# A change to a kernel

A Trainium2 kernel in raw Bass. Each change is traced through the code before it is run; then its result is given, and at the end why.

## The inputs

From the reference program:

~~~python
kernel_name = 'mk_conv_preact_d2_conv_nchw256_c097e9'
~~~

The reference program's inputs, by name, type and shape:

~~~text
x: float32 [4, 256, 64, 64]
L0_conv_cfc: float32 [256, 2]
L0_conv_theta_w: float32 [128, 256]
L0_conv_theta_b: float32 [128]
L0_conv_phi_w: float32 [128, 256]
L0_conv_phi_b: float32 [128]
L0_conv_g_w: float32 [128, 256]
L0_conv_g_b: float32 [128]
L0_conv_out_w: float32 [256, 128]
L0_conv_out_b: float32 [256]
L1_conv_w_qkv: float32 [768, 256]
L1_conv_w_out: float32 [256, 256]
L1_conv_b_out: float32 [256]
L1_conv_g: float32 [256]
~~~

## The kernel

This version passes the check below. Parts that the changes do not touch are left out, as marked.

~~~python
from contextlib import ExitStack
import concourse.bass as bass
from concourse import mybir
ALU = mybir.AluOpType
ACT = mybir.ActivationFunctionType
F32 = mybir.dt.float32
F32R = mybir.dt.float32r
AX = mybir.AxisListType
P = 128
N, C, L = 4, 256, 4096
KT = C // P
CH = C // 2
CK = 512
NCK = L // CK
QT = CK // P
NQ = 4
QW = L // NQ
JQ = QW // P
JT = L // P
GROUPS = 32
GC = C // GROUPS
# ... lines 22 to 27 left out
N_PAR = 13
def nonlocal_block(nc, x, par, wth, wph, wg, wout, x1):
    ctx = ExitStack()
    with ctx:
        def sb(name, shape, dt=F32):
            return ctx.enter_context(nc.sbuf_tensor(name, shape, dt))
        def sem(name):
            return ctx.enter_context(nc.semaphore(name))
        probs = sb("probs", [P, QT * NQ, QW])
        phi_h = sb("phi_h", [P, L], F32R)
        phi_l = sb("phi_l", [P, L], F32R)
        gT_h = sb("gT_h", [P, JT, P], F32R)
        gT_l = sb("gT_l", [P, JT, P], F32R)
        xs = sb("xs", [P, KT, L])
        pT_h = sb("pT_h", [P, 4, CK], F32R)
        pT_l = sb("pT_l", [P, 4, CK], F32R)
        th_h = sb("th_h", [P, CK], F32R)
        th_l = sb("th_l", [P, CK], F32R)
# ... lines 46 to 52 stand in the diff
        wph_h = sb("wph_h", [P, KT, CH], F32R)
# ... lines 54 to 60 stand in the diff
        grp = sb("grp", [P, P])
        tick = sb("tick", [P, 3])
        bst = sb("bst", [P, KT, NCK, 6])
        mv = sb("mv", [P, KT, 2])
        me = sb("me", [P, 2, KT])
        gs = sb("gs", [P, 2, KT])
        sm = sb("sm", [P, 12, KT])
        ab = sb("ab", [P, 3, KT])
        mx = sb("mx", [P, QT, NQ])
        nm = sb("nm", [P, QT])
        den = sb("den", [P, 2, QT, NQ])
        dsum = sb("dsum", [P, 2, QT])
        def of_phi(buf, i):
            return buf[:, i * KT * CK:(i + 1) * KT * CK].rearrange("p (k c) -> p k c", k=KT)
        def of_gT(buf, i):
            tiles = KT * QT
            return buf[:, i * tiles:(i + 1) * tiles, :].rearrange("p (k t) q -> p k (t q)", k=KT)
        def of_pT(buf, i):
            return buf[:, KT * i:KT * (i + 1), :]
        s_h = [of_phi(phi_h, 2), of_phi(phi_h, 3), of_phi(phi_l, 2), of_phi(phi_l, 3),
               of_phi(phi_h, 3), of_pT(pT_h, 0), of_pT(pT_h, 1), of_gT(gT_l, 3)]
        s_l = [of_gT(gT_h, 0), of_gT(gT_h, 1), of_gT(gT_l, 2), of_gT(gT_l, 3),
# ... lines 83 to 88 stand in the diff
        w_loaded = sem("w_loaded")
        x_piece = [sem(f"x_piece{i}") for i in range(PIECES)]
        x_loaded = sem("x_loaded")
        sq_loaded = sem("sq_loaded")
        res_loaded = sem("res_loaded")
        res_free = sem("res_free")
        consts = sem("consts")
        const_step = sem("const_step")
        gp_done = sem("gp_done")
        stats = sem("stats")
        step = sem("step")
        root = sem("root")
        ab_ready = sem("ab_ready")
        wh_ready = sem("wh_ready")
        wl_ready = sem("wl_ready")
# ... lines 104 to 110 left out
        g_copied = sem("g_copied")
        phih_ready = sem("phih_ready")
        g_turned = sem("g_turned")
        gTh_ready = sem("gTh_ready")
        gTl_ready = sem("gTl_ready")
        scored = sem("scored")
        a_used = sem("a_used")
        negmax = sem("negmax")
        exped = sem("exped")
        t_ready = sem("t_ready")
        t_used = sem("t_used")
        pTh_ready = sem("pTh_ready")
        th_mm = sem("th_mm")
        thh_ready = sem("thh_ready")
        thl_ready = sem("thl_ready")
# ... lines 126 to 132 stand in the diff
        def a_idx(n, b, t, c):
            return n * A_IMG + NCK + b * A_BLOCK + t * NQ + c
        def a_tail(n, b):
            behind_scores = 0 if isinstance(b, int) and b == NCK - 1 else QT * NQ
            return n * A_IMG + NCK + (b + 1) * A_BLOCK + behind_scores
        def read(uses):
            return uses + 2
        T_STAGE = JT + 1
        T_IMG = NCK * T_STAGE
        T_INV = JT
        assert T_STAGE % 3 == 0
        def t_base(n, b):
            return n * T_IMG + b * T_STAGE
        def used(uses):
            return uses + 3
        def turned(c):
            return psO[:, :] if c % 2 == 0 else psT[:, 1, :]
        def out_tile(k, has_th):
            return psA[:, 1, k * CK:(k + 1) * CK] if has_th else psA[:, k, 0:CK]
        def cell(par, t, q):
            return probs[:, (t * NQ + q) if par == 0 else (q * NQ + t), :]
        x_v = x.rearrange("n (k p) l -> n p k l", p=P)
        x1_v = x1.rearrange("n (k p) l -> n p k l", p=P)
        block = ctx.enter_context(nc.Block())
        @block.sync
        def _(sp):
            for i in range(PIECES):
                cols = slice(i * (L // PIECES), (i + 1) * (L // PIECES))
                sp.dma_start(xs[:, :, cols], x_v[0, :, :, cols]).then_inc(x_piece[i], 16)
# ... lines 162 to 168 stand in the diff
                sp.dma_start(res[:], x_v[n, :, :, bass.ds(b * CK, CK)]).then_inc(res_loaded, 16)
                if has_th:
                    sp.wait_ge(th_mm, n * NCK + b + 2)
                    sp.dma_start(sq[:], x_v[n, :, :, bass.ds((b + 2) * CK, CK)]).then_inc(sq_loaded, 16)
                sp.wait_ge(a_used, read(a_tail(n, b) + 2))
                sp.dma_start(x1_v[n, :, :, bass.ds(b * CK, CK)], res[:]).then_inc(res_free, 16)
            def load_x(n):
                for k in range(KT):
                    sp.dma_start(xs[:, k, :], x_v[n, :, k, :]).then_inc(x_loaded, 16)
            def image(n, last):
                sp.dma_start(sq[:], x_v[n, :, :, 0:CK]).then_inc(sq_loaded, 16)
                sp.wait_ge(th_mm, n * NCK + 1)
                sp.dma_start(sq[:], x_v[n, :, :, CK:2 * CK]).then_inc(sq_loaded, 16)
                sp.wait_ge(phi_mm, (n + 1) * NCK)
                if last:
                    sp.sem_inc(x_loaded, 16 * KT)
                else:
                    load_x(n + 1)
                with sp.Fori(0, (NCK - 2) // 2) as pair:
                    for e in range(2):
                        stage(n, pair * 2 + e, True)
                stage(n, NCK - 2, False)
                stage(n, NCK - 1, False)
            with sp.Fori(0, N - 1) as n:
                image(n, False)
            image(N - 1, True)
            sp.wait_ge(res_free, 16 * (N * NCK + 1))
# ... lines 196 to 202 stand in the diff
            pool.memset(grp[:], 1.0 / GC).then_inc(const_step, 1)
            pool.wait_ge(const_step, 2)
            pool.affine_select(out=ident[:], in_=ident[:], compare_op=ALU.not_equal, fill=1.0, base=0,
                               pattern=[[-1, P]], channel_multiplier=1).then_inc(consts, 1)
            gv = grp[:].rearrange("p (a c) -> p a c", c=GC)
            pool.affine_select(out=gv, in_=gv, compare_op=ALU.is_ge, fill=0.0, base=0,
                               pattern=[[-GC, P // GC], [0, GC]], channel_multiplier=1).then_inc(const_step, 1)
            pool.wait_ge(const_step, 3)
            pool.affine_select(out=gv, in_=gv, compare_op=ALU.is_ge, fill=0.0, base=GC - 1,
                               pattern=[[GC, P // GC], [0, GC]], channel_multiplier=-1).then_inc(consts, 1)
            def carry(i):
                pool.tensor_tensor(tick[:, i:i + 1], ab[:, 0, 0:1], ab[:, 0, 0:1], ALU.add)
            def s_block(n, b):
                pool.wait_ge(sq_loaded, 16 * (n * NCK + b + 1))
                carry(0)
                for k in range(KT):
                    ins = pool.tensor_scalar(sq[:, k, :], sq[:, k, :], ab[:, 0, k:k + 1], ab[:, 1, k:k + 1],
                                             ALU.mult, ALU.add)
                ins.then_inc(sq_ready, 1)
            def s_chunk(n, c):
                cols = slice(c * CK, (c + 1) * CK)
                for k in range(KT):
# ... lines 225 to 230 stand in the diff
                for k in range(KT):
                    ins = pool.tensor_scalar(res[:, k, :], res[:, k, :], ab[:, 2, k:k + 1], ab[:, 1, k:k + 1],
                                             ALU.mult, ALU.add)
# ... lines 234 to 239 stand in the diff
                s_chunk(n, 0)
                s_chunk(n, 1)
            first_chunks(0)
            with pool.Fori(0, N) as n:
                for c in range(2, NCK):
                    s_chunk(n, c)
                    if c == 3:
                        s_block(n, 0)
                s_block(n, 1)
                with pool.Fori(0, (NCK - 2) // 2) as pair:
                    for e in range(2):
                        stage(n, pair * 2 + e, True)
                stage(n, NCK - 2, False)
                stage(n, NCK - 1, False)
                first_chunks(n + 1)
        @block.tensor
        def _(pe):
            pe.wait_ge(consts, 3)
            pe.wait_ge(w_loaded, 80)
            def three_pass(out, lh, ll, rh, rl, start, stop):
                pe.matmul(out, lh, rh, start=start, stop=False)
                pe.matmul(out, ll, rh, start=False, stop=False)
                return pe.matmul(out, lh, rl, start=False, stop=stop)
            def theta(n, b, out):
                pe.wait_ge(sq_ready, n * NCK + b + 1)
                for k in range(KT):
                    ins = pe.matmul(out, wth_s[:, k, :], sq[:, k, :], start=(k == 0), stop=(k == KT - 1))
                ins.then_inc(th_mm, 1)
            def scores(n, b, t, c):
                pe.wait_ge(a_used, read(a_idx(n, b, t, c) - 1))
                for h in range(2):
                    cols = slice(c * QW + h * CK, c * QW + (h + 1) * CK)
                    q = slice(t * P, (t + 1) * P)
                    ins = three_pass(psA[:, c % 2, h * CK:(h + 1) * CK], th_h[:, q], th_l[:, q],
                                     phi_h[:, cols], phi_l[:, cols], True, True)
                ins.then_inc(scored, 1)
            def turn(n, b, e, par, j):
                base = t_base(n, b)
                if j % JQ == 0:
                    pe.wait_ge(exped, (n * NCK + b + 1) * QT * NQ - NQ + j // JQ + 1)
                pe.wait_ge(t_used, used(base + j - 2))
                for t in range(QT):
                    ins = pe.transpose(psT[:, j % 3, t * P:(t + 1) * P],
                                       cell(par, t, j // JQ)[:, (j % JQ) * P:(j % JQ + 1) * P], ident[:])
                ins.then_inc(t_ready, 1)
            def weigh(n, b, j):
                pe.wait_ge(t_used, used(t_base(n, b) + j + 1))
                s = j % 4
                ins = three_pass(psO[:, :], gT_h[:, j, :], gT_l[:, j, :], pT_h[:, s, :], pT_l[:, s, :],
# ... lines 289 to 295 left out
            def stage(n, b, e, par, has_a, has_th):
                base = t_base(n, b)
                for j in range(1, JQ):
                    turn(n, b, e, par, j)
                    if j >= 2:
                        weigh(n, b, j - 2)
                for t in range(QT - 1):
                    for c in range(NQ):
                        if has_a:
                            scores(n, b + 1, t, c)
                        elif (t, c) == (1, 0):
                            group_means(n + 1)
                        for j in range(JQ * (t + 1) + 2 * c, JQ * (t + 1) + 2 * c + 2):
                            turn(n, b, e, par, j)
                            weigh(n, b, j - 2)
                pe.wait_ge(dg_ready, n * NCK + b + 1)
                pe.wait_ge(t_used, used(base + T_INV - 2))
                pe.matmul(psT[:, T_INV % 3, :], ones[:], dg_h[:].rearrange("p t q -> p (t q)"),
                          start=True, stop=False)
                pe.matmul(psT[:, T_INV % 3, :], ones[:], dg_l[:].rearrange("p t q -> p (t q)"),
                          start=False, stop=True).then_inc(t_ready, 1)
                if has_a:
                    scores(n, b + 1, QT - 1, 0)
                weigh(n, b, JT - 2)
                if has_a:
                    scores(n, b + 1, QT - 1, 1)
                    scores(n, b + 1, QT - 1, 2)
                weigh(n, b, JT - 1)
                if has_a:
                    scores(n, b + 1, QT - 1, 3)
                tail = a_tail(n, b)
# ... lines 327 to 341 stand in the diff
            pe.wait_ge(wh_ready, 1)
            pe.wait_ge(wl_ready, 1)
            with pe.Fori(0, N) as n:
                for c in range(NCK + 1):
                    if c == 3:
                        theta(n, 0, psT[:, 0, :])
                    if c < NCK:
                        pe.wait_ge(sh_ready, n * NCK + c + 1)
                        pe.wait_ge(sl_ready, n * NCK + c + 1)
                        pe.wait_ge(a_used, read(n * A_IMG + c - 1))
                        for w_h, w_l, half, done in ((wg_h, wg_l, 1, g_mm), (wph_h, wph_l, 0, phi_mm)):
                            for k in range(KT):
                                ins = three_pass(psA[:, c % 2, half * CK:(half + 1) * CK], w_h[:, k, :], w_l[:, k, :],
                                                 s_h[c][:, k, :], s_l[c][:, k, :], k == 0, k == KT - 1)
                            ins.then_inc(done, 1)
                    if c >= 1:
# ... lines 358 to 360 left out
                        for t in range(QT):
                            ins = pe.transpose(turned(c - 1)[:, t * P:(t + 1) * P],
                                               probs[:, (c - 1) % 2, t * P:(t + 1) * P], ident[:])
# ... lines 364 to 372 left out
                with pe.Fori(0, (NCK - 2) // 2) as pair:
                    for e in range(2):
                        stage(n, pair * 2 + e, 0, e, True, True)
                stage(n, NCK - 2, 0, 0, True, False)
                stage(n, NCK - 1, 1, 1, False, False)
        @block.scalar
        def _(act):
# ... lines 380 to 389 left out
            def s_high(n, c):
                act.wait_ge(s_ready, n * NCK + c + 1)
                act.activation(s_h[c], xs[:, :, c * CK:(c + 1) * CK], ACT.Copy).then_inc(sh_ready, 1)
            def theta_h(n, b, src):
                act.wait_ge(th_mm, n * NCK + b + 1)
                act.activation(th_h[:], src, ACT.Identity,
                               bias=pr[:, C_THB:C_THB + 1]).then_inc(thh_ready, 1)
            def prob_h(n, b, e, j):
                act.wait_ge(t_ready, t_base(n, b) + j + 1)
                act.activation(pT_h[:, j % 4, :], psT[:, j % 3, :], ACT.Copy).then_inc(pTh_ready, 1)
            def stage(n, b, e, par, has_a, has_th):
                for j in range(JQ):
                    prob_h(n, b, e, j)
                    if j % 2 == 0 and j > 0:
                        exp(n, b, par, QT - 1, j // 2)
                for t in range(QT - 1):
                    for c in range(NQ):
                        if has_a and t >= 1:
                            exp(n, b + 1, 1 - par, t - 1, c)
                        for j in range(JQ * (t + 1) + 2 * c, JQ * (t + 1) + 2 * c + 2):
                            prob_h(n, b, e, j)
                        if not has_a and t == 1 and c >= 1:
# ... lines 412 to 422 stand in the diff
            act.wait_ge(w_loaded, 80)
# ... lines 424 to 430 stand in the diff
            s_high(0, 1)
            with act.Fori(0, N) as n:
                for c in range(NCK + 1):
                    if c == 3:
                        theta_h(n, 0, psT[:, 0, :])
                    if c + 2 < NCK:
                        s_high(n, c + 2)
                    if c < NCK:
                        act.wait_ge(g_mm, n * NCK + c + 1)
                        act.activation(probs[:, c % 2, 0:CK], psA[:, c % 2, CK:2 * CK], ACT.Identity,
                                       bias=pr[:, C_GB:C_GB + 1]).then_inc(g_copied, 1)
                        act.wait_ge(phi_mm, n * NCK + c + 1)
                        act.activation(phi_h[:, c * CK:(c + 1) * CK], psA[:, c % 2, 0:CK], ACT.Identity,
                                       bias=pr[:, C_PHB:C_PHB + 1]).then_inc(phih_ready, 1)
                    if c >= 1:
                        act.wait_ge(g_turned, n * NCK + c)
                        act.activation(gT_h[:, (c - 1) * QT:c * QT, :],
                                       turned(c - 1).rearrange("p (t q) -> p t q", t=QT), ACT.Copy).then_inc(gTh_ready, 1)
# ... lines 449 to 453 left out
                with act.Fori(0, (NCK - 2) // 2) as pair:
                    for e in range(2):
                        stage(n, pair * 2 + e, 0, e, True, True)
                stage(n, NCK - 2, 0, 0, True, False)
                stage(n, NCK - 1, 1, 1, False, False)
        @block.vector
        def _(dve):
            tt, ts_ = dve.tensor_tensor, dve.tensor_scalar
# ... lines 462 to 468 left out
            def gate(n, part):
                first = (0, 3, R1, R2, R3)[part]
                count = [first]
# ... lines 472 to 475 left out
                if part == 0:
# ... lines 477 to 482 left out
                    link(tt(sm[:, 0, :], mean, mean, ALU.mult))
                    link(tt(me[:, 1, :], sm[:, 0, :], var, ALU.add))
                elif part == 1:
                    dve.wait_ge(gp_done, n + 1)
                    link(dve.tensor_copy(gs[:].rearrange("p a k -> p (a k)"), psA[:, 0, 0:2 * KT]))
                    link(tt(sm[:, 1, :], gs[:, 0, :], gs[:, 0, :], ALU.mult))
                    link(tt(sm[:, 2, :], gs[:, 1, :], sm[:, 1, :], ALU.subtract))
                    link(ts_(sm[:, 3, :], sm[:, 2, :], EPS_GN, None, ALU.add))
                    assert count[0] == R1
                elif part == 2:
                    dve.wait_ge(root, 3 * n + 1)
                    link(dve.reciprocal(sm[:, 5, :], sm[:, 4, :]))
                    link(tt(sm[:, 0, :], var, sm[:, 5, :], ALU.mult))
                    link(tt(sm[:, 6, :], sm[:, 0, :], sm[:, 5, :], ALU.mult))
                    link(ts_(sm[:, 7, :], sm[:, 6, :], L / (L - 1.0), EPS_STD, ALU.mult, ALU.add))
                    assert count[0] == R2
                elif part == 3:
                    link(tt(sm[:, 0, :], mean, gs[:, 0, :], ALU.subtract))
                    link(tt(sm[:, 1, :], sm[:, 0, :], sm[:, 5, :], ALU.mult))
                    link(tt(sm[:, 2, :], sm[:, 1, :], pr[:, C_CFC0:C_CFC0 + KT], ALU.mult))
                    dve.wait_ge(root, 3 * n + 2)
                    link(tt(sm[:, 6, :], sm[:, 8, :], pr[:, C_CFC1:C_CFC1 + KT], ALU.mult))
                    link(tt(sm[:, 9, :], sm[:, 2, :], sm[:, 6, :], ALU.add))
                    assert count[0] == R3
                else:
# ... lines 508 to 510 left out
                    link(tt(ab[:, 0, :], sm[:, 0, :], sm[:, 5, :], ALU.mult))
                    link(ts_(ab[:, 2, :], ab[:, 0, :], 1.0, None, ALU.add))
                    dve.scalar_tensor_tensor(out=ab[:, 1, :], in0=gs[:, 0, :], scalar=-1.0, in1=ab[:, 0, :],
                                             op0=ALU.mult, op1=ALU.mult).then_inc(ab_ready, 1)
                    assert count[0] == STEPS
            def s_low(n, c):
                dve.wait_ge(sh_ready, n * NCK + c + 1)
                tt(s_l[c], xs[:, :, c * CK:(c + 1) * CK], s_h[c].bitcast(F32),
                   ALU.subtract).then_inc(sl_ready, 1)
            def evac(n, b, par, t, c):
                dve.wait_ge(scored, (n * NCK + b) * QT * NQ + t * NQ + c + 1)
                dve.tensor_scalar(cell(par, t, c), psA[:, c % 2, :], 1.0, None, ALU.mult, ALU.max,
# ... lines 523 to 526 left out
            def low(out, ps, bias, high):
                if bias is None:
                    return dve.tensor_tensor(out, ps, high.bitcast(F32), ALU.subtract)
                return dve.scalar_tensor_tensor(out=out, in0=ps, scalar=bias, in1=high.bitcast(F32),
                                                op0=ALU.add, op1=ALU.subtract)
            def theta_l(n, b, src, done, count):
                dve.wait_ge(thh_ready, n * NCK + b + 1)
                low(th_l[:], src, pr[:, C_THB:C_THB + 1], th_h[:]).then_inc(done, count)
            def prob_l(n, b, e, j):
                dve.wait_ge(pTh_ready, (n * NCK + b) * JT + j + 1)
                low(pT_l[:, j % 4, :], psT[:, j % 3, :], None, pT_h[:, j % 4, :]).then_inc(t_used, 1)
            def inverse_sums(n, b, par):
# ... lines 539 to 543 left out
                for t in range(QT):
                    ins = dve.tensor_scalar(dg_h[:, t, :], ident[:], dsum[:, 1, t:t + 1], None, ALU.mult)
                ins.then_inc(sums, 1)
                dve.wait_ge(sums, (n * NCK + b) * 3 + 3)
                for t in range(QT):
                    ins = dve.scalar_tensor_tensor(out=dg_l[:, t, :], in0=ident[:], scalar=dsum[:, 1, t:t + 1],
                                                   in1=dg_h[:, t, :].bitcast(F32), op0=ALU.mult, op1=ALU.subtract)
                ins.then_inc(dg_ready, 1)
            def stage(n, b, e, par, has_a, has_th):
                for j in range(1, JQ):
                    prob_l(n, b, e, j)
                for t in range(QT - 1):
                    for c in range(NQ):
                        if has_a:
# ... lines 558 to 562 left out
                        if has_a and (t, c) == (1, 1):
                            dve.wait_ge(x_loaded, 16 * KT * (n + 1))
                            channel_stats(b, 0)
                        if has_a and (t, c) == (1, 3):
                            channel_stats(b, 1).then_inc(stats, 1)
                        if not has_a:
                            if (t, c) == (0, 2):
                                chunk_stats(b)
                                gate(n + 1, 0)
                            elif (t, c) == (1, 1):
                                gate(n + 1, 1)
                            elif (t, c) == (1, 2):
                                gate(n + 1, 2)
                            elif (t, c) == (1, 3):
                                gate(n + 1, 3)
                            elif (t, c) == (2, 0):
                                dve.wait_ge(res_ready, n * NCK + b + 1)
                                gate(n + 1, 4)
                            elif t == 2 and c >= 2:
                                s_low(n + 1, c - 2)
                    if has_a:
                        neg_max(n, b + 1, t)
                if has_a:
# ... lines 586 to 593 stand in the diff
                dve.wait_ge(res_ready, n * NCK + b + 1)
                for k in range(KT):
                    if has_th and k == 1:
                        theta_l(n, b + 2, psA[:, 0, 0:CK], a_used, 1)
                    if has_a and k == 1:
                        prob_l(n, b + 1, 1 - e, 0)
                    dve.wait_ge(out_mm, (n * NCK + b) * KT + k + 1)
                    ins = dve.scalar_tensor_tensor(out=res[:, k, :], in0=out_tile(k, has_th),
                                                   scalar=pr[:, C_OUTB + k:C_OUTB + k + 1], in1=res[:, k, :],
                                                   op0=ALU.add, op1=ALU.add)
                    if k == 1 or not has_th:
                        ins.then_inc(a_used, 1)
            dve.wait_ge(consts, 3)
            for c in range(NCK):
                if c % (NCK // PIECES) == 0:
                    dve.wait_ge(x_piece[c // (NCK // PIECES)], 16)
                chunk_stats(c)
            dve.wait_ge(w_loaded, 80)
# ... lines 612 to 617 stand in the diff
            s_low(0, 1)
            with dve.Fori(0, N) as n:
                for c in range(NCK + 1):
                    if c == 3:
                        theta_l(n, 0, psT[:, 0, :], thl_ready, 1)
                    if c + 2 < NCK:
                        s_low(n, c + 2)
                    if c < NCK:
                        dve.wait_ge(phih_ready, n * NCK + c + 1)
                        low(phi_l[:, c * CK:(c + 1) * CK], psA[:, c % 2, 0:CK], pr[:, C_PHB:C_PHB + 1],
                            phi_h[:, c * CK:(c + 1) * CK]).then_inc(a_used, 1)
                    if c >= 1:
                        dve.wait_ge(gTh_ready, n * NCK + c)
                        js = slice((c - 1) * QT, c * QT)
                        low(gT_l[:, js, :], turned(c - 1).rearrange("p (t q) -> p t q", t=QT), None,
# ... lines 633 to 639 left out
                with dve.Fori(0, (NCK - 2) // 2) as pair:
                    for e in range(2):
                        stage(n, pair * 2 + e, 0, e, True, True)
                stage(n, NCK - 2, 0, 0, True, False)
                stage(n, NCK - 1, 1, 1, False, False)
R1, R2, R3, STEPS = 7, 11, 16, 20
def linear_attention_block(nc, x1, par, wqkv, wout, y):
    ctx = ExitStack()
    with ctx:
        def sb(name, shape, dt=F32):
            return ctx.enter_context(nc.sbuf_tensor("l1_" + name, shape, dt))
        def sem(name):
            return ctx.enter_context(nc.semaphore("l1_" + name))
        xb = sb("xb", [P, 2, KT, L])
        kraw = sb("kraw", [P, KT, L])
        vT = sb("vT", [P, JT, C])
# ... lines 656 to 659 left out
        wh = sb("wh", [P, KT, 3 * C], F32R)
        wl = sb("wl", [P, KT, 3 * C], F32R)
        wo = sb("wo", [P, KT, C])
        kT = sb("kT", [P, KT, CK])
        qs = sb("qs", [P, 2, 2, C])
# ... lines 665 to 671 left out
        pr = sb("pr", [P, N_PAR])
# ... lines 673 to 683 left out
        wf = kraw[:, :, 0:3 * C]
        ke = tf
        mT = kraw[:, 0, 0:2 * C].rearrange("p (g o) -> p g o", g=KT)
        cT = kraw[:, 0, 4 * C:5 * C].rearrange("p (g o) -> p g o", g=KT)
# ... lines 688 to 699 left out
        consts = sem("consts")
# ... lines 701 to 748 left out
        def _(sp):
            for i in range(PIECES):
                cols = slice(i * (L // PIECES), (i + 1) * (L // PIECES))
                sp.dma_start(xb[:, 0, :, cols], x1_v[0, :, :, cols]).then_inc(x_piece[i], 16)
            for dst, src in ((wf, wqkv.rearrange("(k p) o -> p k o", p=P)),
                             (wo[:], wout.rearrange("(k p) o -> p k o", p=P)), (pr[:], par[:, :])):
# ... lines 755 to 768 left out
        def _(pool):
            pool.memset(ident[:], 0.0).then_inc(const_step, 1)
            pool.memset(grp[:], 1.0 / GC).then_inc(const_step, 1)
            pool.memset(omean[:], 1.0 / C).then_inc(consts, 1)
            pool.memset(epsc[:], EPS_LN).then_inc(consts, 1)
            pool.memset(cm[:], 0.0).then_inc(consts, 1)
# ... lines 775 to 777 left out
            pool.affine_select(out=ident[:], in_=ident[:], compare_op=ALU.not_equal, fill=1.0, base=0,
                               pattern=[[-1, P]], channel_multiplier=1).then_inc(consts, 1)
            gv = grp[:].rearrange("p (a c) -> p a c", c=GC)
            pool.affine_select(out=gv, in_=gv, compare_op=ALU.is_ge, fill=0.0, base=0,
                               pattern=[[-GC, P // GC], [0, GC]], channel_multiplier=1).then_inc(const_step, 1)
            pool.wait_ge(const_step, 3)
            pool.affine_select(out=gv, in_=gv, compare_op=ALU.is_ge, fill=0.0, base=GC - 1,
                               pattern=[[GC, P // GC], [0, GC]], channel_multiplier=-1).then_inc(consts, 1)
            def t_low(n, c, buf):
                pool.wait_ge(th_ready, n * NCK + c + 1)
                pool.tensor_tensor(t_l[:, buf, :, :], tf[:], t_h[:, buf, :, :].bitcast(F32),
                                   ALU.subtract).then_inc(tl_ready, 1)
            def q_norm(n, c, h):
                pool.wait_ge(q_inv, n * NP + c * 2 + h + 1)
                v = qs[:, h, :, :].rearrange("p t (a d) -> p (t a) d", d=DH)
                pool.tensor_tensor(v, v, rq[:, h, 2, :].unsqueeze(2).to_broadcast([P, 2 * HEADS, DH]),
                                   ALU.mult).then_inc(q_normed, 1)
# ... lines 795 to 816 left out
        def _(pe):
# ... lines 818 to 821 left out
            pe.wait_ge(consts, 5)
            group_means(0)
            pe.wait_ge(w_loaded, 48)
            for k in range(KT):
                ins = pe.matmul(ps[:, 0, 0:1], omean[:], pr[:, C_BOUT + k:C_BOUT + k + 1],
# ... lines 827 to 830 left out
            def qv(n, c, buf, h, first):
                if first:
# ... lines 833 to 835 left out
                for t in range(2):
                    at = slice((2 * h + t) * P, (2 * h + t + 1) * P)
                    for k in range(KT):
                        for i, (a, b) in enumerate(((t_h, wh), (t_l, wh), (t_h, wl))):
                            ins = pe.matmul(ps[:, 2 * h + t, :], a[:, buf, k, at], b[:, k, 0:2 * C],
                                            start=(k == 0 and i == 0), stop=(k == KT - 1 and i == 2))
                ins.then_inc(qv_mm, 1)
            def k_proj(n, c, buf, o, first):
                if first:
# ... lines 845 to 847 left out
                w = slice((4 + o) * P, (5 + o) * P)
# ... lines 849 to 853 left out
            def q_turn(n, c, h, first):
                pe.wait_ge(q_normed, n * NP + c * 2 + h + 1)
                if not first:
# ... lines 857 to 866 left out
            def chunk_qkv(n, c, buf, first, second=False):
                if not first:
                    pe.wait_ge(tl_ready, n * NCK + c + 1)
                    pe.wait_ge(th_ready, n * NCK + c + 1)
                    qv(n, c, buf, 0, first)
                k_proj(n, c, buf, 0, first)
                if not first:
                    q_turn(n, c - 1, 1, second)
                qv(n, c, buf, 1, first)
                k_proj(n, c, buf, 1, first)
                q_turn(n, c, 0, first)
            def k_turn(n, c, o, first):
                pe.wait_ge(k_exped, n * NS + c * KT + o + 1)
                if not first:
# ... lines 881 to 892 left out
            def y_prod(n, c, par, first):
                if not first:
# ... lines 895 to 904 left out
            with pe.Fori(0, N) as n:
# ... lines 906 to 931 left out
                for g in range(KT):
                    ins = pe.matmul(ps[:, 1, g * C:(g + 1) * C], cT[:, g, :], wo[:, g, :], start=True, stop=True)
# ... lines 934 to 946 left out
        def _(act):
            act.wait_ge(w_loaded, 48)
            for k in range(KT):
                act.activation(wh[:, k, 0:C], wf[:, k, 0:C], ACT.Copy)
                act.activation(wh[:, k, C:2 * C], wf[:, k, 2 * C:3 * C], ACT.Copy)
                act.activation(wh[:, k, 2 * C:3 * C], wf[:, k, C:2 * C], ACT.Copy).then_inc(wh_ready, 1)
            act.wait_ge(consts, 5)
            def t_high(n, c, buf):
                act.wait_ge(t_normed, n * NCK + c + 1)
                act.activation(t_h[:, buf, :, :], tf[:], ACT.Copy).then_inc(th_ready, 1)
# ... lines 957 to 959 left out
            def v_copy(n, c, h):
                act.activation(vT[:, bass.ds(c * QT + 2 * h, 2), :], ps[:, 2 * h:2 * h + 2, C:2 * C],
                               ACT.Copy).then_inc(v_copied, 1)
            def q_copy(n, c, h):
                act.wait_ge(q_turned, n * NP + c * 2 + h + 1)
                act.activation(q[:, :, bass.ds(c * CK + h * 2 * P, 2 * P)],
                               ps[:, 6 + h, :].rearrange("p (o t) -> p o t", o=KT), ACT.Copy).then_inc(q_copied, 1)
            def chunk_qkv(n, c, buf, first, more):
                if more and not first:
# ... lines 969 to 971 left out
                if not first:
# ... lines 973 to 980 left out
            def k_exp(n, c, o, first):
                if first:
# ... lines 983 to 992 left out
            def y_copy(n, c, par, first):
                if not first:
# ... lines 995 to 1038 left out
        def _(dve):
            def heads(ap):
                return ap.rearrange("p t (a d) -> p t a d", d=DH)
            def t_norm(n, c, half, first=False):
                if not first:
                    dve.wait_ge(tl_ready, n * NCK + c)
                for k in range(KT):
                    ins = dve.tensor_scalar(tf[:, k, :], xb[:, half, k, chunk(c)], ab[:, 0, k:k + 1],
                                            ab[:, 1, k:k + 1], ALU.mult, ALU.add)
                ins.then_inc(t_normed, 1)
            def q_shift(n, c, h):
                i = n * NP + c * 2 + h
                dve.wait_ge(qv_mm, i + 1)
                src = heads(ps[:, 2 * h:2 * h + 2, 0:C])
                dve.tensor_reduce(rq[:, h, 0, :], src, AX.X, ALU.max).then_inc(q_maxed, 1)
                dve.wait_ge(q_maxed, i + 1)
                dve.tensor_tensor(heads(qs[:, h, :, :]), src,
                                  rq[:, h, 0, :].rearrange("p (t a) -> p t a", t=2).unsqueeze(3)
                                  .to_broadcast([P, 2, HEADS, DH]), ALU.subtract).then_inc(q_shifted, 1)
            def q_sum(n, c, h):
                i = n * NP + c * 2 + h
                dve.wait_ge(q_exped, i + 1)
                dve.tensor_reduce(rq[:, h, 1, :], heads(qs[:, h, :, :]), AX.X, ALU.add).then_inc(q_summed, 1)
                dve.wait_ge(q_summed, i + 1)
                dve.reciprocal(rq[:, h, 2, :], rq[:, h, 1, :]).then_inc(q_inv, 1)
            def k_copy(n, c, o):
                dve.wait_ge(k_mm, n * NS + c * KT + o + 1)
                dve.tensor_scalar(kraw[:, o, chunk(c)], ps[:, 4 + o, :], 1.0, None, ALU.mult, ALU.max,
# ... lines 1067 to 1071 left out
            def kT_copy(n, c, o, first):
                if not first:
# ... lines 1074 to 1076 left out
            def z_and_y(n, c, par, half):
                dve.wait_ge(rstd_ready, n * NCK + c + 1)
                for o in range(KT):
                    ins = tt(yb[:, par, o, :], yb[:, par, o, :], rstd[:, par, :], ALU.mult)
                ins.then_inc(z_ready, 1)
                dve.wait_ge(z_ready, n * NCK + c + 1)
                for o in range(KT):
                    at = xb[:, half, o, chunk(c)]
                    ins = dve.scalar_tensor_tensor(out=at, in0=yb[:, par, o, :], scalar=pr[:, C_LNG + o:C_LNG + o + 1],
                                                   in1=at, op0=ALU.mult, op1=ALU.add)
                ins.then_inc(y_ready, 1)
            tt = dve.tensor_tensor
            mean, var = mv[:, :, 0], mv[:, :, 1]
            class Steps:
                def __init__(self, sem, first, done=0):
                    self.sem, self.first, self.done = sem, first, done
                def __call__(self, ins):
                    self.done += 1
                    ins.then_inc(self.sem, 1)
                    dve.wait_ge(self.sem, self.first + self.done)
            def channel_means(n):
# ... lines 1098 to 1104 left out
                link(tt(sm[:, 0, :], mean, mean, ALU.mult))
                link(tt(me[:, 1, :], sm[:, 0, :], var, ALU.add))
            def norm_columns(n):
# ... lines 1108 to 1110 left out
                link(tt(sm[:, 1, :], gs[:, 0, :], gs[:, 0, :], ALU.mult))
                link(tt(sm[:, 2, :], gs[:, 1, :], sm[:, 1, :], ALU.subtract))
# ... lines 1113 to 1116 left out
                link(dve.scalar_tensor_tensor(out=ab[:, 1, :], in0=gs[:, 0, :], scalar=-1.0, in1=ab[:, 0, :],
                                              op0=ALU.mult, op1=ALU.mult))
# ... lines 1119 to 1132 left out
            dve.wait_ge(consts, 5)
# ... lines 1134 to 1136 left out
            dve.tensor_scalar(bc[:], pr[:, C_BOUT:C_BOUT + KT], bsum[:], None,
                              ALU.subtract).then_inc(bc_ready, 1)
            for k in range(KT):
                dve.wait_ge(wh_ready, k + 1)
                for dst, src in ((0, 0), (C, 2 * C), (2 * C, C)):
                    ins = dve.tensor_tensor(wl[:, k, dst:dst + C], wf[:, k, src:src + C],
                                            wh[:, k, dst:dst + C].bitcast(F32), ALU.subtract)
                ins.then_inc(wl_ready, 1)
            dve.tensor_reduce(wsum[:, 0, :], wo[:], AX.X, ALU.add).then_inc(wo_step, 1)
            dve.wait_ge(wo_step, 1)
            dve.tensor_scalar(wsum[:, 1, :], wsum[:, 0, :], -1.0 / C, None, ALU.mult).then_inc(wo_step, 1)
            dve.wait_ge(wo_step, 2)
            for k in range(KT):
                ins = dve.tensor_scalar(wo[:, k, :], wo[:, k, :], wsum[:, 1, k:k + 1], None, ALU.add)
            ins.then_inc(wo_step, 1)
            t_norm(0, 1, 0)
            q_shift(0, 0, 0)
            with dve.Fori(0, N // 2) as two:
              for half in range(2):
# ... lines 1156 to 1167 stand in the diff
                    chunk_qk(c)
                chunk_qk(NCK - 1, last=True)
                dve.wait_ge(x_loaded[1 - half], two * 16 * KT + 16 * KT)
                for o in range(KT):
                    kT_copy(n, 0, o, True)
                chunk_stats(0, 1 - half)
                with dve.Fori(1, NCK) as c:
                    for o in range(KT):
                        kT_copy(n, c, o, False)
                    chunk_stats(c, 1 - half)
                mlink = Steps(m_step, n * M_STEPS)
                dve.wait_ge(k_exped, (n + 1) * NS)
                mlink(dve.tensor_reduce(kcol[:, 1, :], kst[:, :, 1, :], AX.X, ALU.add))
                mlink(dve.reciprocal(kcol[:, 2, :], kcol[:, 1, :]))
                dve.wait_ge(ctx_mm, (n + 1) * NS)
                for g in range(KT):
                    for a in range(P // DH):
                        r = slice(a * DH, (a + 1) * DH)
                        ins = dve.tensor_scalar(cm[r, g, r], ps[r, 6 + g, r], DH ** -0.5 / L, None, ALU.mult)
                mlink(ins)
                dve.wait_ge(m_mm, 2 * n + 1)
                mlink(dve.tensor_copy(kraw[:, 0, 4 * C:5 * C], ps[:, 0, 0:KT * P]))
                channel_means(n + 1)
                dve.wait_ge(m_mm, 2 * n + 2)
                for g in range(KT):
                    ins = dve.tensor_scalar(mT[:, g, :], ps[:, 1, g * C:(g + 1) * C], kcol[:, 2, g:g + 1], None,
                                            ALU.mult)
# ... lines 1195 to 1205 left out
def program(nc, x, par, wth, wph, wg, wout, wqkv, wo, y):
    x1 = nc.dram_tensor("x1_between", [N, C, L], F32, kind="Internal").ap()
    nonlocal_block(nc, x, par, wth, wph, wg, wout, x1)
    linear_attention_block(nc, x1, par, wqkv, wo, y)
def kernel(**inputs):
# ... lines 1211 to 1216 left out
    par = np.concatenate([columns(a) for a in (
        i["L0_conv_cfc"][:, 0], i["L0_conv_cfc"][:, 1], i["L0_conv_theta_b"], i["L0_conv_phi_b"], i["L0_conv_g_b"],
        i["L0_conv_out_b"], i["L1_conv_b_out"], i["L1_conv_g"])], axis=1)
    arrays = {"x": i["x"].reshape(N, C, L), "par": par, "wth": i["L0_conv_theta_w"].T, "wph": i["L0_conv_phi_w"].T,
              "wg": i["L0_conv_g_w"].T, "wout": i["L0_conv_out_w"].T, "wqkv": i["L1_conv_w_qkv"].T,
# ... lines 1222 to 1227 left out
    args.append(nc.dram_tensor("out_y", [N, C, L], F32, kind="ExternalOutput").ap())
    program(nc, *args)
    r = run_bass_kernel_spmd(nc, [fed], core_ids=[0])
    return r.results[0]["out_y"].reshape(N, C, 64, 64)
~~~

## The check

Each version is built for the chip and then run in the instruction-level simulator with its race detector on. The run must end, and the outputs must be finite and agree with the reference within bounds. A version can fail by a data race, a semaphore race, a deadlock, NaN or inf, wrong values, a read of memory that it has not written, or a refusal by the build. The simulator fills memory that was never written with NaN and refuses most reads of bytes that still belong to an earlier tile.

## Change 1, to the kernel above

~~~diff
--- before.py
+++ after.py
@@ -46,7 +46,8 @@
         sq = sb("sq", [P, KT, CK])
         res = sb("res", [P, KT, CK])
         o_n = sb("o_n", [P, CK])
-        rb = sb("rb", [P, CK])
+        o_h = sb("o_h", [P, CK], F32R)
+        o_l = sb("o_l", [P, CK], F32R)
         dg_h = sb("dg_h", [P, QT, P], F32R)
         dg_l = sb("dg_l", [P, QT, P], F32R)
         wth_s = sb("wth_s", [P, KT, CH])
@@ -54,7 +55,8 @@
         wph_l = sb("wph_l", [P, KT, CH], F32R)
         wg_h = sb("wg_h", [P, KT, CH], F32R)
         wg_l = sb("wg_l", [P, KT, CH], F32R)
-        wout_s = sb("wout_s", [P, C])
+        wout_h = sb("wout_h", [P, C], F32R)
+        wout_l = sb("wout_l", [P, C], F32R)
         pr = sb("pr", [P, N_PAR])
         ident = sb("ident", [P, P])
         ones = sb("ones", [P, P], F32R)
@@ -83,6 +85,7 @@
                of_gT(gT_h, 3), of_pT(pT_l, 0), of_pT(pT_l, 1), of_gT(gT_h, 3)]
         wph_s, wg_s = (probs[:, 12, i * KT * CH:(i + 1) * KT * CH].rearrange("p (k c) -> p k c", k=KT)
                        for i in range(2))
+        wout_s = probs[:, 13, 0:C]
         psA = ctx.enter_context(nc.psum_tensor("psA", [P, 2, 2 * CK], F32))
         psT = ctx.enter_context(nc.psum_tensor("psT", [P, 3, CK], F32))
         psO = ctx.enter_context(nc.psum_tensor("psO", [P, CK], F32))
@@ -126,7 +129,8 @@
         out_mm = sem("out_mm")
         sums = sem("sums")
         dg_ready = sem("dg_ready")
-        rb_ready = sem("rb_ready")
+        oh_ready = sem("oh_ready")
+        ol_ready = sem("ol_ready")
         pv_done = sem("pv_done")
         A_BLOCK = QT * NQ + 2
         A_IMG = NCK + NCK * A_BLOCK + 2
@@ -162,7 +166,7 @@
             for dst, src in ((wth_s[:], wth.rearrange("(k p) o -> p k o", p=P)),
                              (wph_s, wph.rearrange("(k p) o -> p k o", p=P)),
                              (wg_s, wg.rearrange("(k p) o -> p k o", p=P)),
-                             (wout_s[:], wout[:, :]), (pr[:], par[:, :])):
+                             (wout_s, wout[:, :]), (pr[:], par[:, :])):
                 sp.dma_start(dst, src).then_inc(w_loaded, 16)
             def stage(n, b, has_th):
                 sp.wait_ge(res_free, 16 * (n * NCK + b + 1))
@@ -196,7 +200,7 @@
         @block.gpsimd
         def _(pool):
             pool.memset(ident[:], 0.0).then_inc(const_step, 1)
-            pool.memset(rb[:, 0:P], 1.0).then_inc(consts, 1)
+            pool.memset(o_n[:, 0:P], 1.0).then_inc(consts, 1)
             pool.memset(tick[:, 0:1], 0.0).then_inc(res_free, 16)
             pool.memset(tick[:, 1:2], 0.0).then_inc(t_used, 3)
             pool.memset(tick[:, 2:3], 0.0).then_inc(a_used, 2)
@@ -225,6 +229,9 @@
                     ins = pool.tensor_scalar(xs[:, k, cols], xs[:, k, cols], ab[:, 0, k:k + 1], ab[:, 1, k:k + 1],
                                              ALU.mult, ALU.add)
                 ins.then_inc(s_ready, 1)
+            def out_low(n, b):
+                pool.wait_ge(oh_ready, n * NCK + b + 1)
+                pool.tensor_tensor(o_l[:], o_n[:], o_h[:].bitcast(F32), ALU.subtract).then_inc(ol_ready, 1)
             def stage(n, b, has_th):
                 pool.wait_ge(res_loaded, 16 * (n * NCK + b + 1))
                 carry(2)
@@ -234,6 +241,7 @@
                 ins.then_inc(res_ready, 1)
                 if has_th:
                     s_block(n, b + 2)
+                out_low(n, b)
             def first_chunks(n):
                 pool.wait_ge(ab_ready, n + 1)
                 carry(1)
@@ -327,15 +335,16 @@
                 if has_th:
                     pe.wait_ge(a_used, read(tail - 1))
                     theta(n, b + 2, psA[:, 0, 0:CK])
-                pe.wait_ge(t_used, used(base + T_INV + 1))
+                pe.wait_ge(ol_ready, n * NCK + b + 1)
                 for k in range(KT):
                     if has_th:
                         if k == 0:
                             pe.wait_ge(a_used, read(tail))
                     else:
                         pe.wait_ge(a_used, read(tail - 1 + k))
-                    pe.matmul(out_tile(k, has_th), wout_s[:, k * P:(k + 1) * P], o_n[:],
-                              start=True, stop=True).then_inc(out_mm, 1)
+                    w = slice(k * P, (k + 1) * P)
+                    three_pass(out_tile(k, has_th), wout_h[:, w], wout_l[:, w], o_h[:], o_l[:],
+                               True, True).then_inc(out_mm, 1)
                     if has_a and k == (0 if has_th else 1):
                         turn(n, b + 1, 1 - e, 1 - par, 0)
             group_means(0)
@@ -412,11 +421,12 @@
                             gate_root(n + 1, c - 1)
                         if not has_a and t == 2 and c >= 2:
                             s_high(n + 1, c - 2)
-                act.wait_ge(t_ready, t_base(n, b) + T_INV + 1)
-                act.activation(rb[:], psT[:, T_INV % 3, :], ACT.Copy).then_inc(rb_ready, 1)
                 if has_a:
                     for c in range(NQ):
                         exp(n, b + 1, 1 - par, QT - 2, c)
+                act.wait_ge(t_used, used(t_base(n, b) + T_INV + 1))
+                act.activation(o_h[:], o_n[:], ACT.Copy).then_inc(oh_ready, 1)
+                if has_a:
                     exp(n, b + 1, 1 - par, QT - 1, 0)
                 if has_th:
                     theta_h(n, b + 2, psA[:, 0, 0:CK])
@@ -424,7 +434,8 @@
             for i in range(3):
                 gate_root(0, i)
             act.wait_ge(consts, 3)
-            act.activation(ones[:], rb[:, 0:P], ACT.Copy)
+            act.activation(ones[:], o_n[:, 0:P], ACT.Copy)
+            act.activation(wout_h[:], wout_s, ACT.Copy)
             act.activation(wph_h[:], wph_s, ACT.Copy)
             act.activation(wg_h[:], wg_s, ACT.Copy).then_inc(wh_ready, 1)
             s_high(0, 0)
@@ -586,8 +597,8 @@
                     for c in range(NQ - 1):
                         evac(n, b + 1, 1 - par, QT - 1, c)
                 dve.wait_ge(pv_done, n * NCK + b + 1)
-                dve.wait_ge(rb_ready, n * NCK + b + 1)
-                dve.tensor_tensor(o_n[:], psO[:], rb[:], ALU.mult).then_inc(t_used, 1)
+                dve.wait_ge(t_ready, t_base(n, b) + T_INV + 1)
+                dve.tensor_tensor(o_n[:], psO[:], psT[:, T_INV % 3, :], ALU.mult).then_inc(t_used, 1)
                 if has_a:
                     evac(n, b + 1, 1 - par, QT - 1, NQ - 1)
                     neg_max(n, b + 1, QT - 1)
@@ -612,6 +623,7 @@
             for part in range(5):
                 gate(0, part)
             dve.wait_ge(wh_ready, 1)
+            tt(wout_l[:], wout_s, wout_h[:].bitcast(F32), ALU.subtract)
             tt(wph_l[:], wph_s, wph_h[:].bitcast(F32), ALU.subtract)
             tt(wg_l[:], wg_s, wg_h[:].bitcast(F32), ALU.subtract).then_inc(wl_ready, 1)
             s_low(0, 0)
@@ -1156,12 +1168,15 @@
                 n = two * 2 + half
                 def chunk_qk(c, first=False, last=False):
                     for h in range(2):
-                        if not (first and h == 0):
+                        if first and h == 0:
+                            q_sum(n, c, 0)
+                        else:
                             q_shift(n, c, h)
                         k_copy(n, c, h)
                         if last:
                             k_max(n, h)
-                        q_sum(n, c, h)
+                        if not (first and h == 0):
+                            q_sum(n, c, h)
                 chunk_qk(0, first=True)
                 with dve.Fori(1, NCK - 1) as c:
                     t_norm(n, c + 1, half)
~~~

### Trace

1. Hunks in order.
 - SBUF: `rb` goes. `o_h`, `o_l` [128,512] and `wout_h`, `wout_l` [128,256], all F32R, come. `wout_s` becomes `probs[:, 13, 0:C]`.
 - Semaphores: `rb_ready` goes; `oh_ready` and `ol_ready` come.
 - SP: the `wout` DMA targets the probs slice.
 - Pool: the ones memset moves to `o_n[:, 0:P]`; `out_low` is added at the end of `stage`.
 - PE: the wait before the output product becomes `ol_ready`; the product becomes three passes.
 - ACT: the `rb` copy goes; after the QT-2 exps comes a wait on `t_used` and the write of `o_h`. Startup takes ones from `o_n` and makes `wout_h`.
 - DVE: `o_n` is now `psO` times `psT[:, T_INV % 3, :]`; `wout_l` is added at startup.
 - Second block: `q_sum(n, 0, 0)` moves ahead of the first `k_copy`.

2. Space, in bytes per partition. probs 65536, phi 32768, gT 32768, xs 32768, pT 16384, th 4096 make 184320. sq and res 8192, o_n 2048, o_h and o_l 4096, dg 4096, wth_s 1024, the four wph/wg halves 4096 and wout halves 2048 bring 209920. pr 52, ident, ones and grp 1536, and the small tensors 804 bring 212312. The Trainium skill gives about 208 KiB usable, so about 500 bytes remain, enough for modest padding of small tensors.

3. Is `wout_s` overwritten early? Cell 13 is (t=3, q=1) for par 0, and DVE writes it in an `evac` that waits for `scored`, which PE increments behind its wait on `wl_ready`, and DVE increments `wl_ready` after `tt(wout_l[:], wout_s, ...)`. ACT reads it before the activation that increments `wh_ready`, and DVE does `dve.wait_ge(wh_ready, 1)`. The prologue's `g_copied` writes use slots 0 and 1. `w_loaded` still gathers 5 × 16 = 80, and both readers wait for 80. No overlap.

4. Ones from `o_n`: Pool's memset increments `consts`, ACT waits `act.wait_ge(consts, 3)`, and DVE's first write of `o_n` lies behind its wait on `wh_ready`, which ACT increments later than the ones copy. Closed.

5. Reuse of `o_n`, `o_h`, `o_l` from block b to b+1. Pool's read ends with `ol_ready`, PE waits for it and increments `out_mm`, and DVE waits `out_mm` before it reaches the next `o_n`. The next `o_h` waits for that `o_n` through `t_used`, and the next `o_l` for `oh_ready`. The removed PE wait on `used(base + T_INV + 1)` is covered by the chain DVE → `t_used` → ACT → `oh_ready` → Pool → `ol_ready`. The count agrees: 33 increments per stage plus 3 initial gives base + 36.

6. Operands of `dve.tensor_tensor(o_n[:], psO[:], psT[:, T_INV % 3, :], ALU.mult)`. T_INV is 32, so the second operand is psT bank 2: both inputs lie in PSUM. The Trainium skill says a VectorE instruction may take at most one PSUM tensor input, and that the second of two is read as zeros without an error report. On the chip that would make `o_n` zero, hence wrong values. Whether the builder rejects it, or the simulator models it, no printed line shows. The removed `rb` copy was what kept one operand in SBUF. This stands as a fault of uncertain appearance.

7. New wait on Pool: can `out_low` block something its own consumer needs? In a middle stage, n=0, b=2: Pool does `res_ready`, then `s_block(n, 4)`, then waits `oh_ready` ≥ 3. PE's `theta(n, 4, ...)` needs `sq_ready`, issued before that wait. ACT does the QT-2 exps, whose scores come from the same stage, then waits `t_used`. DVE writes `o_n` after evac 0..2 of QT-1, ahead of evac 3. No cycle there.

8. Stage b = NCK-2 = 6 has `has_th` False: Pool only computes res and waits for `oh_ready` ≥ 7. ACT gets there with exps of block 7, which need nothing further from Pool. It goes through.

9. Last stage, n=0, b=7, `has_a` False. Pool's program is `stage(n, NCK - 1, False)` and then `first_chunks(n + 1)`. Its stage now ends in `out_low(n, b)` with `pool.wait_ge(oh_ready, n * NCK + b + 1)`, that is `oh_ready` ≥ 8.

10. Who raises `oh_ready` to 8? ACT, at the end of its stage 7. Earlier in that same stage stands `if not has_a and t == 2 and c >= 2: s_high(n + 1, c - 2)`. At t=2, c=2 this is `s_high(1, 0)`, whose first line is `act.wait_ge(s_ready, n * NCK + c + 1)` = 9.

11. Who raises `s_ready` to 9? The printed increment is in Pool's `s_chunk`. For image 0, `first_chunks(0)` does chunks 0 and 1 and the loop does 2 to 7, giving 8. The ninth comes from `s_chunk(1, 0)` inside `first_chunks(1)`, which Pool issues after `out_low(0, 7)`.
 So ACT waits for Pool's ninth `s_ready`, and Pool waits for ACT's eighth `oh_ready`. Could another route supply either? `oh_ready` is incremented only beside the `o_h` activation, and ACT executes its stream in order. Before the change Pool's last stage ended at `res_ready`, so `first_chunks(1)` could run once `gate(n + 1, 4)` gave `ab_ready`.

12. DVE is caught too: `s_low(1, 0)` at t=2, c=2 waits `sh_ready` ≥ 9, which `s_high(1, 0)` would increment. `o_n` of block 7 is therefore never reached. The cycle depends on no timing.

13. Three-pass output: the `wout` halves and `o_h`, `o_l` are F32R with K = 128 and N = 512, and each `out_tile` is one 2 KiB bank. Start and stop are set once per group, so accumulation is sound. PE already waits `wh_ready` and `wl_ready`.

14. Second block: `q_sum(n, 0, 0)` now waits `q_exped` before `k_copy(n, 0, 0)`. The ACT order inside `chunk_qkv` is left out, so this is not decided; the run would not get so far.

15. Ranking. The circular wait between Pool and ACT at the end of image 0 is certain on every schedule if the program is built. The two-PSUM multiply could end the run earlier as a build refusal, or give wrong values, but a deadlock stops the run before outputs can be compared. The forecast is a deadlock, with a refusal by the build as the main alternative.

Verdict before the run: it deadlocks (chance of passing: 3 in 100).

### Result

The version was refused by the build.

~~~text
AssertionError: tensor_tensor: in0 and in1 cannot both be in PSUM; an instruction reads at most one non-scalar input from PSUM (copy one to SBUF first)
  line 1223, in program: nonlocal_block(nc, x, par, wth, wph, wg, wout, x1)
  line 470, in nonlocal_block: @block.vector
  line 654, in _: stage(n, pair * 2 + e, 0, e, True, True)
  line 601, in stage: dve.tensor_tensor(o_n[:], psO[:], psT[:, T_INV % 3, :], ALU.mult).then_inc(t_used, 1)
~~~

## Trying a fix

Step 6: line 601 gives `tensor_tensor` PSUM `in0` `psO` and `in1` `psT`. DVE must stage the sums in `o_n`, with a semaphore before the multiply. Steps 9 to 12 stand too: Pool must run `first_chunks(n + 1)` before `out_low` of block `NCK - 1`.

~~~diff
--- before.py
+++ after.py
@@ -132,4 +132,5 @@
         oh_ready = sem("oh_ready")
         ol_ready = sem("ol_ready")
+        inv_copied = sem("inv_copied")
         pv_done = sem("pv_done")
         A_BLOCK = QT * NQ + 2
@@ -242,5 +243,6 @@
                 if has_th:
                     s_block(n, b + 2)
-                out_low(n, b)
+                if not (isinstance(b, int) and b == NCK - 1):
+                    out_low(n, b)
             def first_chunks(n):
                 pool.wait_ge(ab_ready, n + 1)
@@ -261,4 +263,5 @@
                 stage(n, NCK - 1, False)
                 first_chunks(n + 1)
+                out_low(n, NCK - 1)
         @block.tensor
         def _(pe):
@@ -599,5 +602,7 @@
                 dve.wait_ge(pv_done, n * NCK + b + 1)
                 dve.wait_ge(t_ready, t_base(n, b) + T_INV + 1)
-                dve.tensor_tensor(o_n[:], psO[:], psT[:, T_INV % 3, :], ALU.mult).then_inc(t_used, 1)
+                dve.tensor_copy(o_n[:], psT[:, T_INV % 3, :]).then_inc(inv_copied, 1)
+                dve.wait_ge(inv_copied, n * NCK + b + 1)
+                dve.tensor_tensor(o_n[:], psO[:], o_n[:], ALU.mult).then_inc(t_used, 1)
                 if has_a:
                     evac(n, b + 1, 1 - par, QT - 1, NQ - 1)
~~~

The multiply reads one PSUM operand, its copy is ordered by `inv_copied`, and earlier readers of `o_n` lie behind `out_mm`. No SBUF is added and `t_used` keeps 33 increments per stage. Pool raises the ninth `s_ready` before waiting for the eighth `oh_ready`, so the cycle opens. The main risk left is `q_sum` before `k_copy` in the second block, whose ACT order is left out. A pass is likely. Chance of passing: 82 in 100.

The patched version passed the check.

The run confirms that the patched version builds, finishes and agrees; it was not run on a chip. The patch cures both faults: DVE stages bank 2 in `o_n`, and Pool issues both chunks before the last `out_low`. The direct two-PSUM multiply is given up, and block 7's `out_low` now follows those chunks. ACT stays free of the `rb` copy. Neither cure was tested alone. The "must" on staging was too strong: the rule asks only that one of the two inputs lie outside PSUM. ACT's startup read of the ones in `o_n` lies behind `wh_ready`, not `out_mm`.

## Why change 1 failed

The rule that decides the case is the Trainium skill's: a VectorE instruction may take at most one tensor input from PSUM. The ACT copy to SBUF `rb`, ordered by `rb_ready`, kept the multiply within it before the change.

The second fault was never reached in a run. Its rule: an engine must not wait for work that itself needs a later instruction of the same engine. Before the change nothing stood between Pool's last `stage` and `first_chunks(n + 1)`.

The trace in hindsight. Step 6 had the cause and the removed copy's role; as no printed line shows a builder check, it left open how the fault would appear. Step 15 went wrong in its ranking, "The forecast is a deadlock, with a refusal by the build as the main alternative", and the verdict followed it.

Its sentence on the cycle is conditional: "certain on every schedule if the program is built". That condition did not hold. The operand declarations and T_INV % 3 = 2 show an instruction that breaks a stated hardware rule on every emission, and the check lists a refusal by the build among the ways to fail. A refusal while emitting precedes any wait.

The recounts hold: 212312 bytes with about 500 left, base + 36, `s_ready` ≥ 9 against `oh_ready` ≥ 8. Steps 7 to 12 read the waits correctly from the printed lines, though no run shows the cycle: the failing version was not built, and the patched version no longer has it. Step 14 rightly left `q_sum` undecided; the patched version keeps that order and passes.

To carry over. When a change writes a two-tensor VectorE instruction or moves one of its inputs, check the memory of both: at most one tensor input may lie in PSUM, and pointer scalars do not count. Where the builder checks a hardware rule, as it does here, rank a breach of it ahead of a deadlock at run time, since the build meets it first.
